# A change to a kernel

A Trainium2 kernel in Tile. Each change is traced through the code before it is run; then its result is given, and at the end why.

## The kernel

This version passes the check below.

~~~python
import math
from contextlib import ExitStack
import numpy as np
import concourse.bass as bass
import concourse.tile as tile
from concourse import mybir
from concourse.masks import make_identity
F32 = mybir.dt.float32
I32 = mybir.dt.int32
AF = mybir.ActivationFunctionType
ALU = mybir.AluOpType
PSUM = bass.MemoryType.PSUM
DRAM = bass.MemoryType.DRAM
S = 128
C = 192
CH = 96
GROUP = 6
NC = 16
L = S // 2 + 1
LO, HI = 19, 109
WIN = HI - LO
DI = 384
NJ = DI // 128
NS = 16
RANK = 12
T = 512
ROWS = 8
PIECE = ROWS * S
NPIECE = S // ROWS
TWO_PI_HI = 6.28125
TWO_PI_MID = 0.0019350051879882812
TWO_PI_LO = 2.0 * math.pi - TWO_PI_HI - TWO_PI_MID
ROUND = 12582912.0
PI_F32 = 3.1415925
def _bc(ap, axis, n):
    a = ap.unsqueeze(axis)
    shape = list(a.shape)
    shape[axis] = n
    return a.to_broadcast(shape)
def _group_stats(nc, small, psum, g_ones, mv, out, eps):
    ps = psum.tile([CH, 512], F32, name="ps")
    nc.tensor.matmul(ps[:, 0:2], g_ones, mv[:, :, 0], start=True, stop=True)
    nc.vector.tensor_scalar(out[:, :, 0], ps[:, 0:2], 1.0 / GROUP, None, ALU.mult)
    d = small.tile([CH, 2], F32, name="gs_d")
    nc.vector.tensor_sub(d, mv[:, :, 0], out[:, :, 0])
    nc.vector.tensor_mul(d, d, d)
    nc.vector.tensor_add(d, d, mv[:, :, 1])
    ps2 = psum.tile([CH, 512], F32, name="ps")
    nc.tensor.matmul(ps2[:, 0:2], g_ones, d, start=True, stop=True)
    v = small.tile([CH, 2], F32, name="gs_v")
    nc.vector.tensor_scalar(v, ps2[:, 0:2], 1.0 / GROUP, eps, ALU.mult, ALU.add)
    nc.scalar.activation(v, v, AF.Sqrt)
    nc.vector.reciprocal(out[:, :, 1], v)
def _polar(nc, pool, re, im, n):
    def tmp():
        return pool.tile([128, NC * L], F32, name="u")[:, 0:n]
    mag, b = tmp(), tmp()
    nc.scalar.activation(mag, re, AF.Square)
    nc.scalar.activation(b, im, AF.Square)
    nc.gpsimd.tensor_add(mag, mag, b)
    nc.scalar.activation(mag, mag, AF.Sqrt)
    ax, ay, big, pha = b, tmp(), tmp(), tmp()
    nc.scalar.activation(ax, re, AF.Abs)
    nc.scalar.activation(ay, im, AF.Abs)
    nc.vector.tensor_tensor(big, ax, ay, ALU.max)
    nc.vector.tensor_scalar(big, big, 1e-37, None, ALU.max)
    nc.vector.tensor_tensor(pha, ax, ay, ALU.min)
    nc.vector.reciprocal(big, big)
    nc.vector.tensor_mul(pha, pha, big)
    nc.vector.tensor_tensor(ax, ay, ax, ALU.is_gt)
    nc.scalar.activation(pha, pha, AF.Arctan)
    nc.vector.tensor_scalar(ay, pha, -1.0, math.pi / 2, ALU.mult, ALU.add)
    nc.vector.copy_predicated(pha, ax.bitcast(I32), ay)
    nc.vector.tensor_scalar(ax, re, 0.0, None, ALU.is_lt)
    nc.vector.tensor_scalar(ay, pha, -1.0, math.pi, ALU.mult, ALU.add)
    nc.vector.copy_predicated(pha, ax.bitcast(I32), ay)
    nc.vector.scalar_tensor_tensor(
        pha.bitcast(I32), im.bitcast(I32), -2147483648, pha.bitcast(I32),
        ALU.bitwise_and, ALU.bitwise_or,
    )
    return mag, pha
def _from_polar(nc, pool, half_pi, mag, pha, n):
    def tmp():
        return pool.tile([128, NC * L], F32, name="u")[:, 0:n]
    k, co = tmp(), tmp()
    nc.vector.tensor_scalar(k, pha, 1.0 / (2.0 * math.pi), ROUND, ALU.mult, ALU.add)
    nc.vector.tensor_scalar(k, k, -ROUND, None, ALU.add)
    for part in (TWO_PI_HI, TWO_PI_MID, TWO_PI_LO):
        nc.vector.scalar_tensor_tensor(pha, k, -part, pha, ALU.mult, ALU.add)
    nc.vector.tensor_scalar(pha, pha, PI_F32, -PI_F32, ALU.min, ALU.max)
    nc.scalar.activation(co, pha, AF.Abs)
    nc.scalar.activation(co, co, AF.Sin, bias=half_pi, scale=-1.0)
    nc.scalar.activation(pha, pha, AF.Sin)
    nc.vector.tensor_mul(pha, pha, mag)
    nc.vector.tensor_mul(mag, co, mag)
    return mag, pha
def layer0(tc, x, xmid, st2, w):
    nc = tc.nc
    B = x.shape[0]
    with ExitStack() as ctx:
        def pool(name, bufs, **kw):
            return ctx.enter_context(tc.tile_pool(name=name, bufs=bufs, **kw))
        cp = pool("l0c", 1)
        dram = pool("l0d", 2, space=DRAM)
        xp = pool("l0x", 5)
        xnp = pool("l0n", 2)
        sp = pool("l0s", 2)
        imp = pool("l0i", 2)
        zp = pool("l0z", 2)
        up = pool("l0u", 10)
        qp = pool("l0q", 1)
        psA = pool("l0p", 4, space=PSUM)
        psB = pool("l0r", 2, space=PSUM)
        def const(name):
            src = w[name]
            t = cp.tile(list(src.shape), F32, name="c_" + name)
            nc.sync.dma_start(out=t, in_=src)
            return t
        g_ones, w1T, w2T, c0T, c0b = (const(k) for k in ("g_ones", "w1T", "w2T", "c0T", "c0b"))
        bd, bdb, rm = const("bd"), const("bdb"), const("rowmask")
        fr_cat, fr_lhs, fi_cat = const("fr_cat"), const("fr_lhs"), const("fi_cat")
        rf_cat, rf_lhs, ri_cat, ri_out = (const(k) for k in ("rf_cat", "rf_lhs", "ri_cat", "ri_out"))
        half_pi = cp.tile([128, 1], F32, name="half_pi")
        nc.vector.memset(half_pi, math.pi / 2)
        magC = cp.tile([128, 18, WIN + 2], F32, name="magC")
        nc.vector.memset(magC, 0.0)
        dmag = []
        zrow = cp.tile([1, S], F32, name="zrow")
        nc.vector.memset(zrow, 0.0)
        for i in range(min(2, B)):
            d = dram.tile([NC * S + 2, S], F32, name=f"dmag{i}", bufs=1)
            nc.sync.dma_start(out=d[0:1, :], in_=zrow)
            nc.sync.dma_start(out=d[NC * S + 1 : NC * S + 2, :], in_=zrow)
            dmag.append(d)
        def split(v):
            return v.rearrange("(t p) f -> p t f", p=CH)
        def load(b, p):
            xt = xp.tile([CH, 2, PIECE], F32, name="xt")
            src = x[b].rearrange("c h w -> c (h w)")[:, p * PIECE : (p + 1) * PIECE]
            nc.sync.dma_start(out=xt, in_=split(src))
            return xt
        def bn(st, p, xt):
            for t in range(2):
                for q in range(PIECE // 512):
                    nc.vector.bn_stats(
                        st[:, t, p * (PIECE // 512) + q, :], xt[:, t, q * 512 : (q + 1) * 512]
                    )
        def bn_done(st, out):
            mv = sp.tile([CH, 2, 2], F32, name="mv")
            for t in range(2):
                nc.vector.bn_aggr(mv[:, t, :], st[:, t, :, :])
            _group_stats(nc, sp, psA, g_ones, mv, out, 1e-5)
        def normalized(xt, gst):
            xn = xnp.tile([CH, 2, PIECE], F32, name="xn")
            for t in range(2):
                nc.vector.tensor_scalar(
                    xn[:, t, :], xt[:, t, :], gst[:, t, 0:1], gst[:, t, 1:2],
                    ALU.subtract, ALU.mult,
                )
            return xn
        def analyse(xT, c0, cat, lhs, nl, g):
            z = zp.tile([128, 2, 4, S], F32, name="z")[:, :, :, 0:nl]
            for q in range(2):
                ps = psA.tile([128, 512], F32, name="ps")
                v = ps[:, 0 : 4 * nl].rearrange("p (c r l) -> p c r l", c=2, r=2)
                for cc in range(2):
                    nc.tensor.matmul(
                        v[:, cc].rearrange("p r l -> p (r l)"), xT[:, c0 + 4 * g + 2 * q + cc, :],
                        cat, start=True, stop=True,
                    )
                nc.scalar.copy(z[:, :, 2 * q : 2 * q + 2, :], v.rearrange("p c r l -> p r c l"))
            out = []
            for first, second in ((0, 2), (1, 0)):
                ps = psA.tile([128, 512], F32, name="ps")
                v = ps[:, 0 : 4 * nl].rearrange("p (c l) -> p c l", c=4)
                nc.tensor.matmul(v, lhs[:, first, :], z[:, 0], start=True, stop=False)
                nc.tensor.matmul(v, lhs[:, second, :], z[:, 1], start=False, stop=True)
                out.append(ps[:, 0 : 4 * nl])
            return out
        def spectrum(xT, c0, cat, lhs, nl, groups):
            n = 4 * nl * len(groups)
            re = up.tile([128, NC * L], F32, name="u")[:, 0:n]
            im = up.tile([128, NC * L], F32, name="u")[:, 0:n]
            for i, g in enumerate(groups):
                pr, pi = analyse(xT, c0, cat, lhs, nl, g)
                at = slice(4 * nl * i, 4 * nl * (i + 1))
                nc.scalar.copy(re[:, at], pr)
                nc.vector.tensor_scalar(im[:, at], pi, 0.0, None, ALU.add)
                yield
            return _polar(nc, up, re, im, n)
        def by_row(d, c0, nch):
            return d[c0 * S : (c0 + nch) * S, :].rearrange("(c k) l -> k c l", k=S)
        def linear(i, rhs, n):
            ps = psA.tile([128, 512], F32, name="ps")
            nc.tensor.matmul(ps[:, 0:n], bd[:, i, :], rhs, start=True, stop=True)
            return ps[:, 0:n]
        def analysis(b, got):
            st = sp.tile([CH, 2, NPIECE * (PIECE // 512), 6], F32, name="st")
            for p in range(NPIECE):
                bn(st, p, load(b, p))
                yield
            gst = sp.tile([CH, 2, 2], F32, name="gst")
            bn_done(st, gst)
            xT = imp.tile([128, 2 * NC, S], F32, name="img")
            for p in range(NPIECE):
                xn = normalized(load(b, p), gst)
                ps = psA.tile([128, 512], F32, name="ps")
                v = ps[:, 0 : ROWS * 2 * NC].rearrange("p (r c) -> p r c", r=ROWS)
                for r in range(ROWS):
                    for t in range(2):
                        nc.tensor.matmul(
                            v[:, r, :], xn[:, t, r * S : (r + 1) * S], w1T[:, t, NC:],
                            start=t == 0, stop=t == 1,
                        )
                nc.any.tensor_copy(
                    xT[:, :, p * ROWS : (p + 1) * ROWS], v.rearrange("p r c -> p c r")
                )
                yield
            got.update(gst=gst, xT=xT)
        def branches(b, got):
            xT = got["xT"]
            dm = dmag[b % len(dmag)]
            dp = dram.tile([NC * S, S], F32, name="dp")
            for half in range(2):
                mag, pha = yield from spectrum(
                    xT, 0, fr_cat, fr_lhs, S, (2 * half, 2 * half + 1)
                )
                for src, dst in ((mag, dm[1 : NC * S + 1, :]), (pha, dp)):
                    nc.sync.dma_start(
                        out=by_row(dst, 8 * half, 8), in_=src.rearrange("k (c l) -> k c l", c=8)
                    )
            dh = [dram.tile([NC * S, L], F32, name=f"dh{i}") for i in range(2)]
            polar = yield from spectrum(xT, NC, rf_cat, rf_lhs, L, range(4))
            for src, dst in zip(polar, dh):
                nc.sync.dma_start(
                    out=by_row(dst, 0, NC), in_=src.rearrange("k (c l) -> k c l", c=NC)
                )
            magQ = qp.tile([128, 18, S], F32, name="magQ")
            nc.sync.dma_start(
                out=magQ[:, 1:17, :], in_=dm[1 : NC * S + 1, :].rearrange("(p r) l -> p r l", r=16)
            )
            nc.sync.dma_start(
                out=magQ[:, 0:1, :], in_=dm[0 : NC * S, :].rearrange("(p r) l -> p r l", r=16)[:, 0:1, :]
            )
            nc.sync.dma_start(
                out=magQ[:, 17:18, :],
                in_=dm[2 : NC * S + 2, :].rearrange("(p r) l -> p r l", r=16)[:, 15:16, :],
            )
            nc.vector.tensor_tensor(
                magC[:, :, 1 : WIN + 1], magQ[:, :, LO:HI], _bc(rm[:, 0, :], 2, WIN), ALU.mult
            )
            nc.vector.tensor_tensor(
                magQ[:, 1:17, LO:HI], magQ[:, 1:17, LO:HI], _bc(rm[:, 1, 1:17], 2, WIN), ALU.mult
            )
            df = [dram.tile([NC * S, S], F32, name=f"df{i}") for i in range(2)]
            dpv = dp.rearrange("(p r) l -> p (r l)", r=16)
            for half in range(2):
                n = 8 * S
                mo = up.tile([128, NC * L], F32, name="u")[:, 0:n]
                po = up.tile([128, NC * L], F32, name="u")[:, 0:n]
                ph = up.tile([128, NC * L], F32, name="u")[:, 0:n]
                nc.sync.dma_start(out=ph, in_=dpv[:, half * n : (half + 1) * n])
                for q in range(2):
                    r0 = 8 * half + 4 * q
                    at = slice(512 * q, 512 * (q + 1))
                    psf = linear(9, magQ[:, 1 + r0 : 5 + r0, :], 512)
                    pss = psA.tile([128, 512], F32, name="ps")
                    v = pss[:, 0 : 4 * WIN].rearrange("p (r l) -> p r l", r=4)
                    for tap in range(9):
                        i, j = divmod(tap, 3)
                        nc.tensor.matmul(
                            v, bd[:, tap, :], magC[:, r0 + i : r0 + i + 4, j : j + WIN],
                            start=tap == 0, stop=tap == 8,
                        )
                    f = zp.tile([128, 4, S], F32, name="f")
                    s = zp.tile([128, 4, WIN], F32, name="s")
                    nc.scalar.activation(
                        f, psf.rearrange("p (r l) -> p r l", r=4), AF.Identity, bias=bdb[:, 1:2]
                    )
                    fc = f[:, :, LO:HI]
                    rows = slice(1 + r0, 5 + r0)
                    nc.vector.tensor_tensor(fc, fc, _bc(rm[:, 1, rows], 2, WIN), ALU.mult)
                    nc.vector.scalar_tensor_tensor(
                        s, v, bdb[:, 0:1], _bc(rm[:, 0, rows], 2, WIN), ALU.add, ALU.mult
                    )
                    nc.vector.tensor_add(fc, fc, s)
                    nc.scalar.activation(
                        mo[:, at], linear(10, f, 512), AF.Identity, bias=bdb[:, 2:3]
                    )
                    nc.scalar.activation(
                        po[:, at], linear(11, ph[:, at], 512), AF.Identity, bias=bdb[:, 3:4]
                    )
                    yield
                for src, dst in zip(_from_polar(nc, up, half_pi, mo, po, n), df):
                    nc.sync.dma_start(
                        out=dst.rearrange("(p r) l -> p (r l)", r=16)[:, half * n : (half + 1) * n],
                        in_=src,
                    )
            n = NC * L
            di = [dram.tile([NC * S, L], F32, name=f"di{i}") for i in range(2)]
            inner = []
            for src in dh:
                t = up.tile([128, NC * L], F32, name="u")
                nc.sync.dma_start(out=t, in_=src.rearrange("(p r) l -> p (r l)", r=16))
                for q in range(4):
                    at = slice(4 * L * q, 4 * L * (q + 1))
                    nc.scalar.activation(
                        t[:, at], linear(12, t[:, at], 4 * L), AF.Identity, bias=bdb[:, 4:5]
                    )
                inner.append(t)
                yield
            for src, dst in zip(_from_polar(nc, up, half_pi, *inner, n), di):
                nc.sync.dma_start(out=dst.rearrange("(p r) l -> p (r l)", r=16), in_=src)
            img = imp.tile([128, 2 * NC, S], F32, name="img")
            for half in range(2):
                fq = [up.tile([128, NC * L], F32, name="u")[:, 0 : 8 * S] for _ in range(2)]
                fq = [t.rearrange("k (c l) -> k c l", c=8) for t in fq]
                for t, src in zip(fq, df):
                    nc.sync.dma_start(out=t, in_=by_row(src, 8 * half, 8))
                for q in range(4):
                    z = zp.tile([128, 2, 2, S], F32, name="zi")
                    ps = psA.tile([128, 512], F32, name="ps")
                    v = ps.rearrange("p (c r l) -> p c r l", c=2, r=2)
                    for cc in range(2):
                        for r in range(2):
                            nc.tensor.matmul(
                                v[:, cc], fq[r][:, 2 * q + cc, :], fi_cat[:, r], start=r == 0, stop=r == 1
                            )
                    nc.scalar.copy(z, v)
                    ps = psA.tile([128, 512], F32, name="ps")
                    v = ps.rearrange("p (c r l) -> p c r l", c=2, r=2)
                    for cc in range(2):
                        for r in range(2):
                            nc.tensor.matmul(
                                v[:, cc], z[:, cc, r, :], fi_cat[:, r], start=r == 0, stop=r == 1
                            )
                    sq = zp.tile([128, 2, 2, S], F32, name="sq")
                    nc.scalar.activation(sq, v, AF.Square)
                    c = 8 * half + 2 * q
                    nc.gpsimd.tensor_add(img[:, c : c + 2, :], sq[:, :, 0, :], sq[:, :, 1, :])
                    yield
            nc.scalar.activation(img[:, 0:NC, :], img[:, 0:NC, :], AF.Sqrt)
            hq = [up.tile([128, NC * L], F32, name="u") for _ in range(2)]
            hq = [t.rearrange("k (c l) -> k c l", c=NC) for t in hq]
            for t, src in zip(hq, di):
                nc.sync.dma_start(out=t, in_=by_row(src, 0, NC))
            for q in range(4):
                po4 = psA.tile([128, 512], F32, name="ps")
                for e in range(2):
                    z = zp.tile([128, 2, 2, S], F32, name="zi")
                    ps = psA.tile([128, 512], F32, name="ps")
                    v = ps.rearrange("p (c r l) -> p c r l", c=2, r=2)
                    for cc in range(2):
                        for r in range(2):
                            nc.tensor.matmul(
                                v[0:L, cc], hq[r][:, 4 * q + 2 * e + cc, :], ri_cat[:, r],
                                start=r == 0, stop=r == 1,
                            )
                    nc.scalar.copy(z[0:L], v[0:L])
                    for cc in range(2):
                        for r in range(2):
                            at = slice((2 * e + cc) * S, (2 * e + cc + 1) * S)
                            nc.tensor.matmul(
                                po4[:, at], z[0:L, cc, r, :], ri_out[:, r, :], start=r == 0, stop=r == 1
                            )
                nc.vector.tensor_copy(
                    img[:, NC + 4 * q : NC + 4 * q + 4, :], po4.rearrange("p (c l) -> p c l", c=4)
                )
                yield
            dimg = dram.tile([2 * NC, S, S], F32, name="dimg")
            nc.sync.dma_start(out=dimg.rearrange("c h w -> h c w"), in_=img)
            got.update(dimg=dimg)
        def synthesis(b, got):
            gst, dimg = got["gst"], got["dimg"]
            st = sp.tile([CH, 2, NPIECE * (PIECE // 512), 6], F32, name="st")
            dflat = dimg.rearrange("c h w -> c (h w)")
            for p in range(NPIECE):
                xt = load(b, p)
                xn = normalized(xt, gst)
                cat = qp.tile([3 * NC, PIECE], F32, name="cat", bufs=2)
                nc.sync.dma_start(out=cat[NC:, :], in_=dflat[:, p * PIECE : (p + 1) * PIECE])
                x0 = qp.tile([NC, PIECE], F32, name="x0", bufs=2)
                for q in range(PIECE // 512):
                    at = slice(q * 512, (q + 1) * 512)
                    ps = psA.tile([128, 512], F32, name="ps")
                    for t in range(2):
                        nc.tensor.matmul(
                            ps[0:NC], w1T[:, t, 0:NC], xn[:, t, at], start=t == 0, stop=t == 1
                        )
                    nc.scalar.copy(x0[:, at], ps[0:NC])
                    ps = psA.tile([128, 512], F32, name="ps")
                    nc.tensor.matmul(ps[0:NC], c0T, x0[:, at], start=True, stop=True)
                    nc.scalar.activation(cat[0:NC, at], ps[0:NC], AF.Identity, bias=c0b)
                    pr = psB.tile([CH, 2, 512], F32, name="pr")
                    for t in range(2):
                        nc.tensor.matmul(
                            pr[:, t, :], w2T[:, t * CH : (t + 1) * CH], cat[:, at], start=True, stop=True
                        )
                    nc.vector.tensor_add(xt[:, :, at], xt[:, :, at], pr)
                bn(st, p, xt)
                nc.gpsimd.dma_start(
                    out=split(xmid[b][:, p * PIECE : (p + 1) * PIECE]), in_=xt
                )
            bn_done(st, st2[:, b])
        got = [{} for _ in range(B)]
        for _ in analysis(0, got[0]):
            pass
        for b in range(B):
            ahead = analysis(b + 1, got[b + 1]) if b + 1 < B else iter(())
            for _ in branches(b, got[b]):
                next(ahead, None)
            for _ in ahead:
                pass
            synthesis(b, got[b])
def layer1(tc, xmid, out, st2, w, n_tok=S * S):
    nc = tc.nc
    B = len(xmid)
    NCHUNK = n_tok // T
    G = 2
    LEAD, LAG = 5, 3
    with ExitStack() as ctx:
        def pool(name, bufs, **kw):
            return ctx.enter_context(tc.tile_pool(name=name, bufs=bufs, **kw))
        cp = pool("l1c", 1)
        dram = pool("l1d", 3, space=DRAM)
        xp = pool("l1x", 3)
        lp = pool("l1l", 1)
        jp = pool("l1j", 4)
        tp = pool("l1t", 2)
        bcp = pool("l1b", NS // G)
        scp = pool("l1s", 4)
        op = pool("l1o", 1)
        ps1 = pool("l1p", 3, space=PSUM)
        psd = pool("l1q", 1, space=PSUM)
        psa = pool("l1a", 3, space=PSUM)
        psy = pool("l1y", 1, space=PSUM)
        def const(name):
            src = w[name]
            t = cp.tile(list(src.shape), F32, name="c_" + name)
            nc.sync.dma_start(out=t, in_=src)
            return t
        wiT, ln_g, ln_b, xpT, dtT, dtb = (const(k) for k in ("wiT", "ln_g", "ln_b", "xpT", "dtT", "dtb"))
        cw, cb, dp, woT, A = (const(k) for k in ("cw", "cb", "dp", "woT", "A_log"))
        ident = cp.tile([128, 128], F32, name="ident")
        make_identity(nc, ident)
        ones = cp.tile([128, CH], F32, name="ones")
        nc.vector.memset(ones, 1.0)
        eps = cp.tile([128, 1], F32, name="eps")
        nc.vector.memset(eps, 1e-5)
        nmr = cp.tile([CH, B, 2], F32, name="nmr")
        nc.vector.scalar_tensor_tensor(
            nmr, st2[:, :, :, 0], -1.0, st2[:, :, :, 1], ALU.mult, ALU.mult
        )
        bxz = cp.tile([128, 2 * NJ], F32, name="bxz")
        ps = ps1.tile([128, 512], F32, name="ps")
        for m in range(2 * NJ):
            for t in range(2):
                nc.tensor.matmul(
                    ps[:, m : m + 1], wiT[:, t, m * 128 : (m + 1) * 128], ln_b[:, t : t + 1],
                    start=t == 0, stop=t == 1,
                )
        nc.vector.tensor_copy(bxz, ps[:, 0 : 2 * NJ])
        for t in range(2):
            nc.vector.tensor_scalar(wiT[:, t, :], wiT[:, t, :], ln_g[:, t : t + 1], None, ALU.mult)
        nc.scalar.activation(A, A, AF.Exp)
        nc.vector.tensor_scalar(A, A, -1.0, None, ALU.mult)
        dcw = cp.tile([128, NJ, 4, 128], F32, name="dcw")
        ddp = cp.tile([128, NJ, 128], F32, name="ddp")
        for j in range(NJ):
            for k in range(4):
                nc.vector.tensor_scalar(dcw[:, j, k, :], ident, cw[:, j, k : k + 1], None, ALU.mult)
            nc.vector.tensor_scalar(ddp[:, j, :], ident, dp[:, j : j + 1], None, ALU.mult)
        halo = cp.tile([128, NJ, 3], F32, name="halo")
        last = {}
        def psum():
            return ps1.tile([128, 512], F32, name="ps")
        total = B * NCHUNK
        NG = NS // G
        NGR = NJ * NG
        got = [{} for _ in range(total)]
        def load_x(i):
            b, ch = divmod(i, NCHUNK)
            xm = xp.tile([CH, 2, T], F32, name="xm")
            nc.sync.dma_start(
                out=xm, in_=xmid[b][:, ch * T : (ch + 1) * T].rearrange("(t p) f -> p t f", p=CH)
            )
            got[i]["xm"] = xm
        def front(i):
            b, ch = divmod(i, NCHUNK)
            g = got[i]
            xm = g["xm"]
            s = lp.tile([CH, 2, T], F32, name="s")
            for t in range(2):
                nc.scalar.activation(
                    s[:, t, :], xm[:, t, :], AF.Identity,
                    bias=nmr[:, b, t : t + 1], scale=st2[:, b, t, 1:2],
                )
            yield
            mu = psum()
            for t in range(2):
                nc.tensor.matmul(mu[0:CH], ones[0:CH, :], s[:, t, :], start=t == 0, stop=t == 1)
            yield
            nc.vector.scalar_tensor_tensor(
                s, _bc(mu[0:CH], 1, 2), -1.0 / C, s, ALU.mult, ALU.add
            )
            yield
            sq = lp.tile([CH, 2, T], F32, name="sq")
            nc.scalar.activation(sq, s, AF.Square)
            yield
            var = psum()
            for q in range(4):
                for t in range(2):
                    nc.tensor.matmul(
                        var[:, q : q + 1], sq[:, t, q * 128 : (q + 1) * 128], ones[0:CH, 0:1],
                        start=t == 0, stop=t == 1,
                    )
            yield
            rs = tp.tile([128, 4], F32, name="rs")
            nc.scalar.activation(rs, var[:, 0:4], AF.Sqrt, bias=eps, scale=1.0 / C)
            yield
            nc.vector.reciprocal(rs, rs)
            dg = lp.tile([128, 4, 128], F32, name="dg")
            nc.vector.tensor_tensor(dg, _bc(ident, 1, 4), _bc(rs, 2, 128), ALU.mult)
            yield
            rb = psum()
            for q in range(4):
                nc.tensor.matmul(
                    rb[0:CH, q * 128 : (q + 1) * 128], ones, dg[:, q, :], start=True, stop=True
                )
            yield
            nc.vector.tensor_tensor(s, s, _bc(rb[0:CH], 1, 2), ALU.mult)
            yield
            def in_proj(m):
                pp = psum()
                for t in range(2):
                    nc.tensor.matmul(
                        pp, wiT[:, t, m * 128 : (m + 1) * 128], s[:, t, :], start=t == 0, stop=t == 1
                    )
                return pp
            xs = lp.tile([128, NJ, T + 3], F32, name="xs")
            if ch == 0:
                nc.gpsimd.memset(xs[:, :, 0:3], 0.0)
            else:
                nc.gpsimd.tensor_copy(xs[:, :, 0:3], halo)
            for j in range(NJ):
                pp = in_proj(j)
                yield
                nc.scalar.activation(xs[:, j, 3:], pp, AF.Identity, bias=bxz[:, j : j + 1])
            nc.gpsimd.tensor_copy(halo, xs[:, :, T : T + 3])
            def conv(j, pc, half):
                for k in (2 * half, 2 * half + 1):
                    nc.tensor.matmul(
                        pc, dcw[:, j, k, :], xs[:, j, k : k + T], start=k == 0, stop=k == 3
                    )
            u = g["u"] = [jp.tile([128, T], F32, name="u", bufs=5) for _ in range(NJ)]
            zs = g["zs"] = [jp.tile([128, T], F32, name="zs", bufs=5) for _ in range(NJ)]
            def silu_u(j, pc):
                nc.scalar.activation(u[j], pc, AF.Silu, bias=cb[:, j : j + 1])
            def silu_z(j, pp):
                nc.scalar.activation(zs[j], pp, AF.Silu, bias=bxz[:, NJ + j : NJ + j + 1])
            z0 = in_proj(NJ)
            yield
            z1 = in_proj(NJ + 1)
            yield
            silu_z(0, z0)
            silu_z(1, z1)
            c = []
            for j in range(NJ):
                if j == 2:
                    silu_u(0, c[0])
                    silu_u(1, c[1])
                c.append(psum())
                conv(j, c[j], 0)
                yield
                conv(j, c[j], 1)
                yield
            z2 = in_proj(NJ + 2)
            yield
            silu_u(2, c[2])
            silu_z(2, z2)
            yield
            px = psum()
            for j in range(NJ):
                nc.tensor.matmul(
                    px[0 : RANK + 2 * NS], xpT[:, j, :], u[j], start=j == 0, stop=j == NJ - 1
                )
            yield
            xd = tp.tile([RANK + 2 * NS, T], F32, name="xd")
            nc.scalar.copy(xd, px[0 : RANK + 2 * NS])
            dbc = g["dbc"] = dram.tile([2, NS, T], F32, name="dbc")
            nc.sync.dma_start(out=dbc.rearrange("a s t -> (a s) t"), in_=xd[RANK:, :])
            yield
            dt = g["dt"] = [jp.tile([128, T], F32, name="dt") for _ in range(NJ)]
            dtu = g["dtu"] = [jp.tile([128, T], F32, name="dtu") for _ in range(NJ)]
            def dt_proj(j):
                pd = psum()
                nc.tensor.matmul(
                    pd, dtT[:, j * 128 : (j + 1) * 128], xd[0:RANK, :], start=True, stop=True
                )
                return pd
            def softplus(j, pd):
                nc.scalar.activation(dt[j], pd, AF.Softplus, bias=dtb[:, j : j + 1])
            d = [dt_proj(0), dt_proj(1)]
            yield
            d.append(dt_proj(2))
            yield
            for j in range(NJ):
                softplus(j, d[j])
            yield
            for j in range(NJ):
                nc.vector.tensor_mul(dtu[j], dt[j], u[j])
        def load_bc(i, sg):
            t = bcp.tile([128, 2, G, T], F32, name="bc")
            nc.sync.dma_start(
                out=t, in_=got[i]["dbc"][:, sg * G : (sg + 1) * G, :].partition_broadcast(128)
            )
            got[i]["bc", sg] = t
        def inputs(n, k):
            g = got[n]
            j, sg = divmod(k, NG)
            if sg == 0:
                g["dp"] = psd.tile([128, T], F32, name="dp")
                nc.scalar.copy(g["dp"], g["dtu"][j])
            db = scp.tile([128, G, T], F32, name="db")
            if 2 * k % 5 < 2:
                nc.gpsimd.tensor_tensor(db, _bc(g["dtu"][j], 1, G), g["bc", sg][:, 0], ALU.mult)
            else:
                nc.vector.tensor_tensor(db, _bc(g["dp"], 1, G), g["bc", sg][:, 0], ALU.mult)
            g["db", k] = db
        states = [(n, k, q) for n in range(total) for k in range(NGR) for q in range(G)]
        das = {}
        def decay(at):
            if at < len(states):
                n, k, q = states[at]
                j, sg = divmod(k, NG)
                st = sg * G + q
                das[at] = psa.tile([128, T], F32, name="da")
                nc.scalar.activation(das[at], got[n]["dt"][j], AF.Exp, scale=A[:, j, st : st + 1])
        def scans(pos, n, k):
            g = got[n]
            j, sg = divmod(k, NG)
            ch = n % NCHUNK
            if k == 0:
                g["carry"] = tp.tile([128, NJ, NS], F32, name="carry")
                g["before"], last["carry"] = last.get("carry"), g["carry"]
            db = g.pop(("db", k))
            h = scp.tile([128, G, T], F32, name="h", bufs=3)
            for q in range(G):
                st = sg * G + q
                nc.vector.tensor_tensor_scan(
                    h[:, q, :], das.pop(G * pos + q), db[:, q, :],
                    0.0 if ch == 0 else g["before"][:, j, st : st + 1], ALU.mult, ALU.add,
                )
                decay(G * pos + q + 3)
            nc.scalar.copy(g["carry"][:, j, sg * G : (sg + 1) * G], h[:, :, T - 1])
            hc = scp.tile([128, G, T], F32, name="hc")
            nc.gpsimd.tensor_tensor(hc, h, g["bc", sg][:, 1], ALU.mult)
            g["hc", k] = hc
        def sums(n, k):
            g = got[n]
            j, sg = divmod(k, NG)
            if sg == 0:
                g["py", j] = psy.tile([128, T], F32, name="py")
            py, hc = g["py", j], g.pop(("hc", k))
            for q in range(G):
                nc.tensor.matmul(py, ident, hc[:, q, :], start=sg == 0 and q == 0, stop=False)
            if sg == NG - 1:
                nc.tensor.matmul(py, ddp[:, j, :], g["u"][j], start=False, stop=True)
        def gate(n, j):
            g = got[n]
            yg = g["yg", j] = op.tile([128, T], F32, name="yg", bufs=3)
            nc.vector.tensor_mul(yg, g["py", j], g["zs"][j])
        def finish(n):
            b, ch = divmod(n, NCHUNK)
            g = got[n]
            o = op.tile([CH, 2, T], F32, name="o")
            for t in range(2):
                po = psum()
                for j in range(NJ):
                    nc.tensor.matmul(
                        po[0:CH], woT[:, j, t * CH : (t + 1) * CH], g["yg", j],
                        start=j == 0, stop=j == NJ - 1,
                    )
                yield
                nc.vector.tensor_add(o[:, t, :], po[0:CH], g["xm"][:, t, :])
            nc.sync.dma_start(
                out=out[b][:, ch * T : (ch + 1) * T].rearrange("(t p) f -> p t f", p=CH), in_=o
            )
            got[n] = None
        order = [(n, k) for n in range(total) for k in range(NGR)]
        with tc.manual_schedule():
            load_x(0)
            if total > 1:
                load_x(1)
            for _ in front(0):
                pass
            for sg in range(NG):
                load_bc(0, sg)
            for pos in range(2):
                inputs(*order[pos])
            for at in range(3):
                decay(at)
            ahead = front(1) if total > 1 else iter(())
            for _ in range(LEAD):
                next(ahead, None)
            tail = iter(())
            for pos, (n, k) in enumerate(order):
                j, sg = divmod(k, NG)
                if k == NGR - LEAD:
                    for _ in ahead:
                        pass
                    ahead = front(n + 2) if n + 2 < total else iter(())
                if k in (4, 5, 6):
                    next(tail, None)
                next(ahead, None)
                if pos + 2 < len(order):
                    inputs(*order[pos + 2])
                if sg == LAG and pos > LAG:
                    m, q = order[pos - LAG - 1]
                    gate(m, q // NG)
                    if q == NGR - 1:
                        tail = finish(m)
                scans(pos, n, k)
                if pos >= LAG:
                    sums(*order[pos - LAG])
                if k == NGR - 10 and n + 2 < total:
                    load_x(n + 2)
                if k >= NGR - LEAD and n + 1 < total:
                    load_bc(n + 1, k - (NGR - LEAD))
                if k < NG - LEAD and n:
                    load_bc(n, k + LEAD)
            for at in order[-LAG:]:
                sums(*at)
            gate(total - 1, NJ - 1)
            for _ in finish(total - 1):
                pass
def _transforms():
    n = S
    def conv(a, k):
        m = a.shape[-1] + k.shape[0] - 1
        return np.fft.ifft(np.fft.fft(a, n=m, axis=-1) * np.fft.fft(k, n=m))
    def fractional(f):
        a = 0.5
        alpha = a * math.pi / 2
        y = np.zeros((len(f), 2 * n - 1), complex)
        y[:, ::2] = f
        fi = conv(y, np.sinc(np.arange(-(2 * n - 3), 2 * n - 2) / 2.0))[:, 2 * n - 3 : 4 * n - 4]
        fi = np.pad(fi, ((0, 0), (n - 1, n - 1)))
        k = np.arange(-2 * n + 2, 2 * n - 1)
        chirp = np.exp(-1j * math.pi / n * math.tan(alpha / 2) / 4 * k**2)
        c = math.pi / n / math.sin(alpha) / 4
        m = np.arange(-(4 * n - 4), 4 * n - 3)
        r = conv(chirp * fi, np.exp(1j * c * m**2))[:, 4 * n - 4 : 8 * n - 7]
        r = chirp * r * math.sqrt(c / math.pi)
        return np.exp(-1j * (1 - a) * math.pi / 4) * r[:, n - 1 : 3 * n - 2 : 2]
    eye = np.eye(n)
    order = (np.arange(n) + n // 2) % n
    back = np.argsort(order)
    centred = (np.fft.ifft(eye[:, order], axis=-1) * math.sqrt(n))[:, back]
    fT = fractional(eye)
    gT = fractional(centred)
    k = np.outer(np.arange(n), np.arange(n)) % n
    co, si = np.cos(2 * np.pi * np.arange(n) / n), np.sin(2 * np.pi * np.arange(n) / n)
    co[[n // 4, 3 * n // 4]] = 0.0
    si[[0, n // 2]] = 0.0
    co, si = co[k], si[k]
    twice = np.full((L, 1), 2.0)
    twice[[0, L - 1]] = 1.0
    def both(re, im):
        return np.stack([np.concatenate([re, im], 1), np.concatenate([-im, re], 1)], 1)
    got = {
        "fr_cat": np.concatenate([fT.real, fT.imag], 1),
        "fr_lhs": np.stack([fT.real, fT.imag, -fT.imag], 1),
        "fi_cat": both(gT.real, gT.imag),
        "rf_cat": np.concatenate([co[:, :L], -si[:, :L]], 1),
        "rf_lhs": np.stack([co, -si, si], 1),
        "ri_cat": both(co / n, si / n),
        "ri_out": np.stack([twice * co[:L] / n, -twice * si[:L] / n], 1),
    }
    rows = np.arange(8)[:, None] * 16 - 1 + np.arange(18)[None]
    inside = ((rows >= LO) & (rows < HI)).astype(np.float32)
    got["rowmask"] = np.tile(np.stack([inside, 1 - inside], 1), (NC, 1, 1))
    c = np.arange(CH) // GROUP
    got["g_ones"] = c[:, None] == c[None]
    return {k: np.ascontiguousarray(v, np.float32) for k, v in got.items()}
def _laid_out(i):
    f = {k.removeprefix("L0_conv_").removeprefix("L1_conv_"): np.asarray(v) for k, v in i.items()}
    def by_half(a):
        return np.swapaxes(a.reshape(2, CH, *a.shape[1:]), 0, 1)
    def by_tile(a):
        return np.swapaxes(a.reshape(NJ, 128, *a.shape[1:]), 0, 1)
    taps = [f["mag_s_w"][:, :, r, c] for r in range(3) for c in range(3)]
    mats = taps + [f["mag_f_w"], f["mag_w"], f["pha_w"], f["conv_1_w"]]
    bd = np.zeros((NC, 8, len(mats), NC, 8), np.float32)
    for m, a in enumerate(mats):
        for blk in range(8):
            bd[:, blk, m, :, blk] = a.T
    biases = [f[k] for k in ("mag_s_b", "mag_f_b", "mag_b", "pha_b", "conv_1_b")]
    got = {
        "x": f["x"],
        "w1T": by_half(f["conv1_w"].T),
        "w2T": f["conv2_w"].T,
        "c0T": f["conv_0_w"].T,
        "c0b": f["conv_0_b"][:, None],
        "bd": bd.reshape(128, len(mats), 128),
        "bdb": np.stack([np.repeat(b, 8) for b in biases], 1),
        "wiT": by_half(f["in_proj_w"].T),
        "ln_g": by_half(f["ln_g"]),
        "ln_b": by_half(f["ln_b"]),
        "xpT": by_tile(f["x_proj_w"].T),
        "dtT": f["dt_proj_w"].T,
        "dtb": by_tile(f["dt_proj_b"]),
        "cw": by_tile(f["conv_w"][:, 0, :]),
        "cb": by_tile(f["conv_b"]),
        "dp": by_tile(f["Dp"]),
        "woT": by_tile(f["out_proj_w"].T),
        "A_log": by_tile(f["A_log"]),
    }
    return {k: np.ascontiguousarray(v) for k, v in got.items()}
def program(tc, x, out, w):
    B = x.shape[0]
    with (
        tc.tile_pool(name="keep", bufs=1) as keep,
        tc.tile_pool(name="mid", bufs=1, space=DRAM) as mid,
    ):
        st2 = keep.tile([CH, B, 2, 2], F32, name="st2")
        xmid = [mid.tile([C, S * S], F32, name=f"xmid{b}") for b in range(B)]
        layer0(tc, x, xmid, st2, w)
        layer1(tc, xmid, [out[b].rearrange("c h w -> c (h w)") for b in range(B)], st2, w)
def kernel(**inputs):
    import concourse.bacc as bacc
    from concourse.bass_utils import run_bass_kernel_spmd
    nc = bacc.Bacc("TRN2", target_bir_lowering=False, num_devices=1)
    arrays, aps = {}, {}
    for name, a in {**_laid_out(inputs), **_transforms()}.items():
        arrays[f"in_{name}"] = a
        aps[name] = nc.dram_tensor(f"in_{name}", a.shape, mybir.dt.from_np(a.dtype), kind="ExternalInput").ap()
    out = nc.dram_tensor("out_0", aps["x"].shape, F32, kind="ExternalOutput").ap()
    with tile.TileContext(nc) as tc:
        program(tc, aps["x"], out, aps)
    r = run_bass_kernel_spmd(nc, [arrays], core_ids=[0])
    return r.results[0]["out_0"]
~~~

## The check

Each version is built for the chip and then run in the instruction-level simulator with its race detector on. The run must end, and the outputs must be finite and agree with the reference within bounds. A version can fail by a data race, a semaphore race, a deadlock, NaN or inf, wrong values, a read of memory that it has not written, or a refusal by the build. The simulator fills memory that was never written with NaN and refuses most reads of bytes that still belong to an earlier tile. Tile gives a tile its slot at its first write; tiles of one tag take their slots in the order in which the code first writes them, while other ready work may be reordered; a deadlock over slots is found when the kernel is built.

## Change 1, to the kernel above

~~~diff
--- before.py
+++ after.py
@@ -417,7 +417,7 @@
     B = len(xmid)
     NCHUNK = n_tok // T
     G = 2
-    LEAD, LAG = 5, 3
+    LAG, FRONT, BCL = 3, 14, 5
     with ExitStack() as ctx:
         def pool(name, bufs, **kw):
             return ctx.enter_context(tc.tile_pool(name=name, bufs=bufs, **kw))
@@ -515,10 +515,10 @@
                         start=t == 0, stop=t == 1,
                     )
             yield
-            rs = tp.tile([128, 4], F32, name="rs")
-            nc.scalar.activation(rs, var[:, 0:4], AF.Sqrt, bias=eps, scale=1.0 / C)
-            yield
-            nc.vector.reciprocal(rs, rs)
+            nc.scalar.activation(var[:, 4:8], var[:, 0:4], AF.Sqrt, bias=eps, scale=1.0 / C)
+            yield
+            rs = var[:, 8:12]
+            nc.vector.reciprocal(rs, var[:, 4:8])
             dg = lp.tile([128, 4, 128], F32, name="dg")
             nc.vector.tensor_tensor(dg, _bc(ident, 1, 4), _bc(rs, 2, 128), ALU.mult)
             yield
@@ -552,11 +552,12 @@
                     nc.tensor.matmul(
                         pc, dcw[:, j, k, :], xs[:, j, k : k + T], start=k == 0, stop=k == 3
                     )
-            u = g["u"] = [jp.tile([128, T], F32, name="u", bufs=5) for _ in range(NJ)]
-            zs = g["zs"] = [jp.tile([128, T], F32, name="zs", bufs=5) for _ in range(NJ)]
+            u, zs = g["u"], g["zs"] = {}, {}
             def silu_u(j, pc):
+                u[j] = jp.tile([128, T], F32, name="u", bufs=5)
                 nc.scalar.activation(u[j], pc, AF.Silu, bias=cb[:, j : j + 1])
             def silu_z(j, pp):
+                zs[j] = jp.tile([128, T], F32, name="zs", bufs=6)
                 nc.scalar.activation(zs[j], pp, AF.Silu, bias=bxz[:, NJ + j : NJ + j + 1])
             z0 = in_proj(NJ)
             yield
@@ -590,39 +591,40 @@
             dbc = g["dbc"] = dram.tile([2, NS, T], F32, name="dbc")
             nc.sync.dma_start(out=dbc.rearrange("a s t -> (a s) t"), in_=xd[RANK:, :])
             yield
-            dt = g["dt"] = [jp.tile([128, T], F32, name="dt") for _ in range(NJ)]
-            dtu = g["dtu"] = [jp.tile([128, T], F32, name="dtu") for _ in range(NJ)]
+            dt, dtu = g["dt"], g["dtu"] = {}, {}
             def dt_proj(j):
                 pd = psum()
                 nc.tensor.matmul(
                     pd, dtT[:, j * 128 : (j + 1) * 128], xd[0:RANK, :], start=True, stop=True
                 )
                 return pd
-            def softplus(j, pd):
-                nc.scalar.activation(dt[j], pd, AF.Softplus, bias=dtb[:, j : j + 1])
             d = [dt_proj(0), dt_proj(1)]
             yield
             d.append(dt_proj(2))
             yield
             for j in range(NJ):
-                softplus(j, d[j])
+                dt[j] = jp.tile([128, T], F32, name="dt")
+                nc.scalar.activation(dt[j], d[j], AF.Softplus, bias=dtb[:, j : j + 1])
+            yield
             yield
             for j in range(NJ):
-                nc.vector.tensor_mul(dtu[j], dt[j], u[j])
+                dtu[j] = jp.tile([128, T], F32, name="dtu")
+                nc.gpsimd.tensor_tensor(dtu[j], dt[j], u[j], ALU.mult)
         def load_bc(i, sg):
             t = bcp.tile([128, 2, G, T], F32, name="bc")
             nc.sync.dma_start(
                 out=t, in_=got[i]["dbc"][:, sg * G : (sg + 1) * G, :].partition_broadcast(128)
             )
             got[i]["bc", sg] = t
+        def dtu_copy(n, j):
+            g = got[n]
+            g["dp"] = psd.tile([128, T], F32, name="dp")
+            nc.scalar.copy(g["dp"], g["dtu"][j])
         def inputs(n, k):
             g = got[n]
             j, sg = divmod(k, NG)
-            if sg == 0:
-                g["dp"] = psd.tile([128, T], F32, name="dp")
-                nc.scalar.copy(g["dp"], g["dtu"][j])
             db = scp.tile([128, G, T], F32, name="db")
-            if 2 * k % 5 < 2:
+            if sg in (2, 6, 7):
                 nc.gpsimd.tensor_tensor(db, _bc(g["dtu"][j], 1, G), g["bc", sg][:, 0], ALU.mult)
             else:
                 nc.vector.tensor_tensor(db, _bc(g["dp"], 1, G), g["bc", sg][:, 0], ALU.mult)
@@ -660,16 +662,33 @@
             g = got[n]
             j, sg = divmod(k, NG)
             if sg == 0:
-                g["py", j] = psy.tile([128, T], F32, name="py")
+                g["py", j] = psy.tile([128, T // 128, 128], F32, name="py")
             py, hc = g["py", j], g.pop(("hc", k))
             for q in range(G):
-                nc.tensor.matmul(py, ident, hc[:, q, :], start=sg == 0 and q == 0, stop=False)
-            if sg == NG - 1:
-                nc.tensor.matmul(py, ddp[:, j, :], g["u"][j], start=False, stop=True)
+                for blk in range(T // 128):
+                    first = sg == 0 and q == 0 and blk == 0
+                    nc.tensor.matmul(
+                        py[:, blk, :], hc[:, q, blk * 128 : (blk + 1) * 128], ident, start=first,
+                        stop=sg == NG - 1 and q == G - 1 and blk == T // 128 - 1,
+                        is_transpose=True, skip_group_check=True,
+                    )
+        def evacuate(n, j):
+            g = got[n]
+            yt = g["yt", j] = op.tile([128, T // 128, 128], F32, name="yt")
+            nc.scalar.copy(yt, g["py", j])
+        def turn(n, j):
+            g = got[n]
+            pf = g["pf", j] = psum()
+            nc.tensor.matmul(pf, ddp[:, j, :], g["u"][j], start=True, stop=False)
+            for blk in range(T // 128):
+                nc.tensor.matmul(
+                    pf[:, blk * 128 : (blk + 1) * 128], g["yt", j][:, blk, :], ident, start=False,
+                    stop=blk == T // 128 - 1, is_transpose=True, skip_group_check=True,
+                )
         def gate(n, j):
             g = got[n]
             yg = g["yg", j] = op.tile([128, T], F32, name="yg", bufs=3)
-            nc.vector.tensor_mul(yg, g["py", j], g["zs"][j])
+            nc.vector.tensor_mul(yg, g["pf", j], g["zs"][j])
         def finish(n):
             b, ch = divmod(n, NCHUNK)
             g = got[n]
@@ -688,49 +707,68 @@
             )
             got[n] = None
         order = [(n, k) for n in range(total) for k in range(NGR)]
+        fronts = []
+        def start_front(n):
+            if n < total:
+                fronts.append(front(n))
+        def step_fronts():
+            for f in list(fronts):
+                if next(f, f) is f:
+                    fronts.remove(f)
         with tc.manual_schedule():
-            load_x(0)
-            if total > 1:
-                load_x(1)
+            for i in range(min(2, total)):
+                load_x(i)
             for _ in front(0):
                 pass
             for sg in range(NG):
                 load_bc(0, sg)
+            dtu_copy(0, 0)
             for pos in range(2):
                 inputs(*order[pos])
             for at in range(3):
                 decay(at)
-            ahead = front(1) if total > 1 else iter(())
-            for _ in range(LEAD):
-                next(ahead, None)
+            start_front(1)
+            for _ in range(NGR - FRONT):
+                step_fronts()
             tail = iter(())
             for pos, (n, k) in enumerate(order):
                 j, sg = divmod(k, NG)
-                if k == NGR - LEAD:
-                    for _ in ahead:
-                        pass
-                    ahead = front(n + 2) if n + 2 < total else iter(())
-                if k in (4, 5, 6):
+                if k == FRONT:
+                    start_front(n + 2)
+                if k == NGR - 4 and n + 1 < total:
+                    assert len(fronts) == (n + 2 < total), fronts
+                if k in (6, 7, 8):
                     next(tail, None)
-                next(ahead, None)
-                if pos + 2 < len(order):
-                    inputs(*order[pos + 2])
-                if sg == LAG and pos > LAG:
-                    m, q = order[pos - LAG - 1]
+                if pos >= LAG:
+                    sums(*order[pos - LAG])
+                if sg == NG - 4 and pos + 4 < len(order):
+                    m, q = order[pos + 4]
+                    dtu_copy(m, q // NG)
+                if sg == 4 and pos >= NG:
+                    m, q = order[pos - 5]
+                    turn(m, q // NG)
+                if sg == 5 and pos >= NG:
+                    m, q = order[pos - 5 - 1]
                     gate(m, q // NG)
                     if q == NGR - 1:
                         tail = finish(m)
+                step_fronts()
+                if pos + 2 < len(order):
+                    inputs(*order[pos + 2])
                 scans(pos, n, k)
-                if pos >= LAG:
-                    sums(*order[pos - LAG])
-                if k == NGR - 10 and n + 2 < total:
+                if sg == 2 and pos >= NG:
+                    m, q = order[pos - 3]
+                    evacuate(m, q // NG)
+                if k == FRONT - 5 and n + 2 < total:
                     load_x(n + 2)
-                if k >= NGR - LEAD and n + 1 < total:
-                    load_bc(n + 1, k - (NGR - LEAD))
-                if k < NG - LEAD and n:
-                    load_bc(n, k + LEAD)
+                if k >= NGR - BCL and n + 1 < total:
+                    load_bc(n + 1, k - (NGR - BCL))
+                if k < NG - BCL and n:
+                    load_bc(n, k + BCL)
             for at in order[-LAG:]:
                 sums(*at)
+            evacuate(total - 1, NJ - 1)
+            turn(total - 1, NJ - 1)
             gate(total - 1, NJ - 1)
             for _ in finish(total - 1):
                 pass
~~~

### Trace

**1. The diff, hunk by hunk.**
- Constants: `LEAD, LAG = 5, 3` becomes `LAG, FRONT, BCL = 3, 14, 5`.
- `front`: tag `rs` leaves pool `tp`; the values move to columns 4:12 of the PSUM tile `var`.
- `u`, `zs`: dictionaries with the tile made at its write; tag `zs` goes from 5 to 6 bufs.
- `dt`, `dtu`: likewise, 4 bufs each; one extra `yield`; the `dtu` product moves to GpSimd.
- `dtu_copy`: split out of `inputs`; the GpSimd choice becomes `sg in (2, 6, 7)`.
- `sums`: transposes accumulate into `py` [128,4,128]; `evacuate` (new SBUF tag `yt`) and `turn` (`pf`, tag `ps`) are new; `gate` reads `pf`.
- Driver: several fronts run at once; turn, gate and evacuate get new positions.

**2. `var`.** ACT reads `var[:, 0:4]` and writes `var[:, 4:8]` in fp32. DVE writes `var[:, 8:12]` from it, then `tensor_tensor(dg, ident, rs)` has one PSUM input. Columns 4:12 are written before they are read, and Tile orders ACT against DVE within the bank. Legal.

**3. Transposed sums.** Does the `start` of one block wipe another? Only `sg == 0 and q == 0 and blk == 0` starts. The Trainium skill says such a start clears the bits of the whole bank, so blocks 1 to 3 overwrite on first touch and later trips add. It limits the statement that transposes never accumulate to 1- and 2-byte elements; these are fp32. `py[:, blk]` is `hc_blk.T`, [time, channel]. In `turn`, the `ddp` matmul starts all 512 columns, then `yt[:, blk].T` adds [channel, time]. The skip term and the sum both arrive; shapes agree with `zs`.

**4. Order of the new pipeline.** With NG=8, NGR=24: at pos 10 `sums(7)` comes first, then `evacuate` of order[7], j=0. At pos 11 `sums(8)` opens `py` for j=1. At pos 12 `turn` uses order[7]; at pos 13 `gate` uses order[7]. At k=5 of the next chunk, `gate` sees q=23 and starts `finish`, stepped at k=6, 7, 8. The tail does the last sums, evacuate, turn and gate. Nothing is used before it exists.

**5. `dp`, `bc`, `xm`.** `dtu_copy` runs at sg 4 for the next j; the last DVE read of the old `dp` is `inputs` for sg 5, issued at sg 3. Sg 6 and 7 use `dtu` on GpSimd, both operands in SBUF. `load_bc(n+1, 0)` is at k=19 and its old slot was last read at k=16; the eighth load is at k=2, ahead of `inputs` for sg 7 at k=5. `load_x(n+2)` at k=9 follows the finish at k=8. Three `xm` suffice.

**6. Fronts and `ps`.** A front has 28 yields and a final 29th step. At trip k, front(n+1) runs step 11+k and front(n+2), from k=14, step k-13. The 29th falls at k=18, so the assertion at k=20 holds. Live `ps` tiles: at k=4 z0, z1 and pf; at k=7 c0, c1 and po; both three. At k=15, d0, d1 and d2 are live and front(n+2) asks for `mu`, a fourth. Is that a cycle? `mu` on PE needs a softplus on ACT at k=16. ACT before it has decays and carry copies, fed by DVE scans whose `db` is already made. None needs PE work behind `mu`. A stall, with no cycle in the printed dependencies.

**7. `u`, `zs`, `dt`, `dtu`.** At k=11 `silu_u(2)` needs a sixth `u`, released by `turn(n,0)` at k=12. That turn needs `yt` from k=10 and a `ps` slot beside c2 and z2, one being free. No ring. `zs` peaks at six at k=4, until the gate at k=5, and again at k=11, until the gate at k=13. `dt` at k=16 and `dtu` at k=18 hold exactly four.

**8. SBUF space, layer1, bytes per partition (32-byte padding).** Layer0's pools are closed by then.
- `cp`: wiT 6144, ln_g and ln_b 64, xpT 544, dtT 1536, dtb 32, cw 64, cb and dp 64, woT 2304, A 192, ident 512, ones 384, eps, nmr and bxz 96, dcw 6144, ddp 1536, halo 64: 19680.
- `xp`: 3 × 4096 = 12288.
- `lp`: s 4096, sq 4096, dg 2048, xs 6208: 16448.
- `jp`: (5+6+4+4) × 2048 = 38912.
- `tp`: xd 4096, carry 384: 4480.
- `bcp`: 8 × 8192 = 65536.
- `scp`: db 16384, h 12288, hc 16384: 45056.
- `op`: yt 2048, yg 6144, o 4096: 12288.
- `st2` 32, if the batch size is at most 2 (16 bytes per image).

Sum: 19680+12288=31968; +16448=48416; +38912=87328; +4480=91808; +65536=157344; +45056=202400; +12288=214688; +32=214720.

The Trainium skill gives 224 KiB active less 16 KiB of DMA scratch, about 208 KiB, or 212992 bytes. The total is 1728 bytes over. Before the change: 214720 - 2048 (`zs`) - 2048 (`yt`) + 64 (`rs`) = 210688, which fits. Padding adds only a few hundred bytes, so dropping it does not bring the sum under.

**9. PSUM space.** 3+1+3+1 = 8 banks, unchanged; `py` is still 2 KiB.

**10. Weighing.** Order, shapes and names close. Two tags exceed their slots in code order without a printed cycle; a builder holding strictly to code order would report a deadlock there, a possible outcome. The space overrun does not depend on any schedule and is met at allocation. The doubt is the exact size of the reserve, given only as about 208 KiB. The forecast is that the build refuses the kernel for lack of SBUF, through the sixth `zs` and the new `yt`.

Verdict before the run: the build refuses it (chance of passing: 27 in 100).

### Result

The version was refused by the build.

~~~text
ValueError: Not enough space for pool "l1o" with 12 kb per partition, max_allocated=0 in MemoryType.SB. There was 10.125 kb per partition left
  Pool allocated at kernel.py:423
  line 878, in kernel: program(tc, aps["x"], out, aps)
  line 861, in program: tc.tile_pool(name="keep", bufs=1) as keep,
~~~

## Trying a fix

Step 8 found this overrun, through the new `yt` and the sixth `zs`. Pool `l1o` wants 12 kb, its 12288 bytes, and 10.125 kb was left: 1920 bytes short. A repair must free that much; `dg` can reuse the slot of `sq`, dead after the `var` matmuls.

~~~diff
--- before.py
+++ after.py
@@ -520,5 +520,5 @@
             rs = var[:, 8:12]
             nc.vector.reciprocal(rs, var[:, 4:8])
-            dg = lp.tile([128, 4, 128], F32, name="dg")
+            dg = lp.tile([128, 4, 128], F32, name="sq")
             nc.vector.tensor_tensor(dg, _bc(ident, 1, 4), _bc(rs, 2, 128), ALU.mult)
             yield
~~~

The shared tag keeps 4096 bytes and drops 2048, leaving 12.125 kb for `l1o`. The two tiles take turns: `sq` is last read in front step 5, `dg` lives over steps 7 and 8, and the next front writes `sq` after that. The sixth `zs` stays. The hidden risk is slots: a fourth `ps` at k=15 and a sixth `u` at k=11 precede their releases in code order, so a strict builder may still report a deadlock. Chance of passing: 66 in 100.

The patched version stopped with an error in the simulator.

~~~text
RuntimeError: Attempt to read from psum tensor ps_7519 but that data is in the middle of an accumulation group. 
~~~

### A second try, on top of the first

The first fault is gone: the pools fit, the build ran through, and the simulator now shows a fault which the space error hid. Its message names a PSUM tensor `ps_7519` read inside an open accumulation group. The only `ps` tile read without a plain closing matmul is, likely, `pf`: `turn` starts a group over all 512 columns with `ddp`, `stop=False`, and the four transposes after it carry `skip_group_check=True`, the last alone with `stop=True` on columns 384 to 511. `gate` then reads all of `pf`. In `py`, whose writes all carry the flag, `evacuate` read the sums first and no error named it. So the `ddp` matmul must close its own group; `stop` leaves the written bits alone, and the transposes still add.

~~~diff
--- before.py
+++ after.py
@@ -680,5 +680,5 @@
             g = got[n]
             pf = g["pf", j] = psum()
-            nc.tensor.matmul(pf, ddp[:, j, :], g["u"][j], start=True, stop=False)
+            nc.tensor.matmul(pf, ddp[:, j, :], g["u"][j], start=True, stop=True)
             for blk in range(T // 128):
                 nc.tensor.matmul(
~~~

With `stop=True` the checked group over all 512 columns is closed at once, and the transposes with `start=False` find their bits set and add, as they do in `py`. No slot, byte or order changes. Remaining risks are that a transpose with `start=False` reopens the group on blocks 0 to 2, or that the simulator overwrites instead of adding, which would give wrong values. That `py` was read without an error speaks against the first. Chance of passing: 80 in 100.

The patched version passed the check.

The one line that differs writes only `pf`, so the run bears out that `ps_7519` was a `pf` tile, and the simulator's sums agree. The forecast's "as they do in `py`" is loose: blocks 1 to 3 of `py` overwrite on first touch. "must close its own group" was one way, not shown to be the only one. The Trainium skill measures no effect of the last-matmul flag on trn2, so the patch quiets the group check; the sums were already ordered. Nothing was run on a chip.

## Why change 1 failed

The space rule comes from the first message: a pool must fit in what the pools before it leave. By the trace's listing, 202432 bytes before `l1o` plus the 10368 left implies 212800 available. The earlier kernel needed 210688 and so had about 2112 to spare. The change added 2048 for `zs` and 2048 for `yt`, and returned 64 from `rs`: net 4032, so 1920 short. Sharing the slot of `sq` frees 2048, 128 more than the shortfall.

The second rule comes from the two later runs: the simulator refuses a read of PSUM data that is in the middle of an open checked group, and transposes with `skip_group_check=True` did not close the one that `ddp` opened. Before the change `py` was protected: plain matmuls wrote its whole width, and the `ddp` matmul came last with `stop=True`.

On a chip. The build refuses this version, so no program exists and nothing reaches a chip.

The trace in hindsight. The trace's forecast was right. Step 8 decided it by adding up the layer1 pools; its item sizes and its 214720 recount correctly, if the batch size, which is not printed, is at most 2 (`st2` takes 16 bytes per image).

Step 8 is off in one figure: "The total is 1728 bytes over". The message gives 12288 - 10368 = 1920. The limit of 212992 was taken from a page that says about 208 KiB; the message with the listing implies 212800. The cause of the 192 bytes is not printed.

The open doubts of steps 6 and 7, the fourth `ps` tile and the sixth `u`, stand unchanged in the patched version, which builds and runs; so no deadlock follows from them there. Step 3 follows the written bits rightly, but does not ask whether the simulator counts the group in `turn` as closed. With `stop=False` the first try was stopped, and with `stop=True` the patched version passed.

To carry over. When a change adds a tile tag or a buffer to a kernel whose SBUF is nearly full, add up every open pool in bytes per partition against the limit. Where the limit is known only roughly, treat an overrun or a fit of a few hundred bytes as undecided. Where matmuls with and without `skip_group_check` share a PSUM tile, check that each group the simulator tracks is closed before the tile is read.
